# Pass 1: edge correction spread over several chunks on VectorE; pass 2: shorter start-up (padding clear and first PE step)

A Trainium2 kernel in raw Bass, reviewed for correctness before it was run.

## The reference

~~~python
import numpy as np
import jax
import jax.numpy as jnp
def _softmax(x, axis=-1):
    return jax.nn.softmax(x, axis=axis)
def _gelu(x):
    return jax.nn.gelu(x, approximate=True)
def _silu(x):
    return jax.nn.silu(x)
def _sigmoid(x):
    return jax.nn.sigmoid(x)
def _layernorm(x, axis=-1, eps=1e-5):
    m = jnp.mean(x, axis=axis, keepdims=True)
    v = jnp.var(x, axis=axis, keepdims=True)
    return (x - m) / jnp.sqrt(v + eps)
def _scatter_add(tgt, idx, src, axis=0):
    return tgt.at[idx].add(src)
def _segment_sum(src, seg, n):
    return jax.ops.segment_sum(src, seg, n)
kernel_name = 'mk_conv_preact_d2_conv_nchw64_dcf710'
def setup_inputs(seed: int = 0):
    np.random.seed(seed)
    _w = jnp.asarray
    def _rec_inputs():
        import jax
        import jax.numpy as jnp
        _gk = jax.random.key(seed)
        x = -0.000125 + 0.9999 * jax.random.normal(jax.random.fold_in(_gk, 1), (32, 64, 128, 128), jnp.float32)
        return x
    x = _rec_inputs()
    def _L0_conv_setup():
        import jax, jax.numpy as jnp
        import numpy as np
        def dht_2d(x):
            axes = (2, 3)
            f = jnp.fft.fftn(x, axes=axes)
            ff = jnp.fft.fftn(x[..., ::-1, ::-1], axes=axes)
            result = f.real - ff.imag
            norm = jnp.sqrt(jnp.sum(result * result, axis=axes, keepdims=True))
            safe = jnp.where(norm != 0, norm, 1.0)
            return jnp.where(norm != 0, result / safe, 0.0)
        def idht_2d(X):
            n = X.shape[2] * X.shape[3]
            return dht_2d(X) / n
        def _neg_freq(a):
            return jnp.roll(jnp.flip(a, axis=(-1, -2)), shift=(1, 1), axis=(-1, -2))
        def compl_mul2d(x1, x2):
            x1n = _neg_freq(x1)
            x2n = _neg_freq(x2)
            t1 = jnp.einsum('bixy,ioxy->boxy', x1, x2 + x2n)
            t2 = jnp.einsum('bixy,ioxy->boxy', x1n, x2 - x2n)
            return 0.5 * (t1 + t2)
        key = jax.random.key(seed)
        k1, k2 = jax.random.split(key)
        B, Cin, Cout, H, W, M1, M2 = (32, 64, 64, 128, 128, 20, 20)
        scale = 1.0 / (Cin * Cout)
        x = jax.random.normal(k1, (B, Cin, H, W), dtype=jnp.float32)
        weights1 = scale * jax.random.uniform(k2, (Cin, Cout, M1, M2), dtype=jnp.float32)
        return {'x': x, 'weights1': weights1}
    _L0_conv_all = _L0_conv_setup()
    _L0_conv_in = {k: v for k, v in _L0_conv_all.items() if k in ('weights1', )}
    del _L0_conv_all
    def _L1_conv_setup():
        import jax, jax.numpy as jnp
        import numpy as np
        from jax import lax
        EPS = 1e-08
        def _depthwise_sobel(x):
            c = x.shape[1]
            kx = jnp.array([[-1.0, 0.0, 1.0], [-2.0, 0.0, 2.0], [-1.0, 0.0, 1.0]], dtype=x.dtype)
            ky = jnp.array([[1.0, 2.0, 1.0], [0.0, 0.0, 0.0], [-1.0, -2.0, -1.0]], dtype=x.dtype)
            wx = jnp.tile(kx[None, None], (c, 1, 1, 1))
            wy = jnp.tile(ky[None, None], (c, 1, 1, 1))
            dn = lax.conv_dimension_numbers(x.shape, wx.shape, ('NCHW', 'OIHW', 'NCHW'))
            gx = lax.conv_general_dilated(x, wx, window_strides=(1, 1), padding='SAME', dimension_numbers=dn, feature_group_count=c)
            gy = lax.conv_general_dilated(x, wy, window_strides=(1, 1), padding='SAME', dimension_numbers=dn, feature_group_count=c)
            return jnp.sqrt(gx * gx + gy * gy + EPS)
        key = jax.random.key(seed)
        x = jax.random.normal(key, (16, 64, 256, 256), dtype=jnp.float32)
        return {'x': x}
    _L1_conv_all = _L1_conv_setup()
    _L1_conv_in = {k: v for k, v in _L1_conv_all.items() if k in ()}
    del _L1_conv_all
    return {
        "x": x,
        "L0_conv_weights1": _L0_conv_in["weights1"],
    }
def reference(x, L0_conv_weights1):
    import jax
    import jax.numpy as jnp
    def _L0_conv_ref(x, weights1):
        import jax, jax.numpy as jnp
        import numpy as np
        def dht_2d(x):
            axes = (2, 3)
            f = jnp.fft.fftn(x, axes=axes)
            ff = jnp.fft.fftn(x[..., ::-1, ::-1], axes=axes)
            result = f.real - ff.imag
            norm = jnp.sqrt(jnp.sum(result * result, axis=axes, keepdims=True))
            safe = jnp.where(norm != 0, norm, 1.0)
            return jnp.where(norm != 0, result / safe, 0.0)
        def idht_2d(X):
            n = X.shape[2] * X.shape[3]
            return dht_2d(X) / n
        def _neg_freq(a):
            return jnp.roll(jnp.flip(a, axis=(-1, -2)), shift=(1, 1), axis=(-1, -2))
        def compl_mul2d(x1, x2):
            x1n = _neg_freq(x1)
            x2n = _neg_freq(x2)
            t1 = jnp.einsum('bixy,ioxy->boxy', x1, x2 + x2n)
            t2 = jnp.einsum('bixy,ioxy->boxy', x1n, x2 - x2n)
            return 0.5 * (t1 + t2)
        B, _, H, W = x.shape
        Cout = weights1.shape[1]
        M1, M2 = (weights1.shape[2], weights1.shape[3])
        x_ht = dht_2d(x)
        out_modes = compl_mul2d(x_ht[:, :, :M1, :M2], weights1)
        out_ht = jnp.zeros((B, Cout, H, W), dtype=x.dtype)
        out_ht = out_ht.at[:, :, :M1, :M2].set(out_modes)
        return idht_2d(out_ht)
    def _L1_conv_ref(x):
        import jax, jax.numpy as jnp
        import numpy as np
        from jax import lax
        EPS = 1e-08
        def _depthwise_sobel(x):
            c = x.shape[1]
            kx = jnp.array([[-1.0, 0.0, 1.0], [-2.0, 0.0, 2.0], [-1.0, 0.0, 1.0]], dtype=x.dtype)
            ky = jnp.array([[1.0, 2.0, 1.0], [0.0, 0.0, 0.0], [-1.0, -2.0, -1.0]], dtype=x.dtype)
            wx = jnp.tile(kx[None, None], (c, 1, 1, 1))
            wy = jnp.tile(ky[None, None], (c, 1, 1, 1))
            dn = lax.conv_dimension_numbers(x.shape, wx.shape, ('NCHW', 'OIHW', 'NCHW'))
            gx = lax.conv_general_dilated(x, wx, window_strides=(1, 1), padding='SAME', dimension_numbers=dn, feature_group_count=c)
            gy = lax.conv_general_dilated(x, wy, window_strides=(1, 1), padding='SAME', dimension_numbers=dn, feature_group_count=c)
            return jnp.sqrt(gx * gx + gy * gy + EPS)
        return _depthwise_sobel(x)
    def _gn(v, G=32, eps=1e-5):
        B_, C_, H_, W_ = v.shape
        g = v.reshape(B_, G, C_ // G, H_, W_)
        m = jnp.mean(g, axis=(2, 3, 4), keepdims=True)
        s = jnp.var(g, axis=(2, 3, 4), keepdims=True)
        return ((g - m) / jnp.sqrt(s + eps)).reshape(v.shape)
    def _ln_c(v, eps=1e-6):
        m = jnp.mean(v, axis=1, keepdims=True)
        s = jnp.var(v, axis=1, keepdims=True)
        return (v - m) / jnp.sqrt(s + eps)
    def _ln_t(v, eps=1e-5):
        m = jnp.mean(v, axis=-1, keepdims=True)
        s = jnp.var(v, axis=-1, keepdims=True)
        return (v - m) / jnp.sqrt(s + eps)
    def _to_tokens(v):
        B_, C_, H_, W_ = v.shape
        return v.reshape(B_, C_, H_ * W_).transpose(0, 2, 1)
    def _from_tokens(t, like):
        B_, C_, H_, W_ = like.shape
        return t.transpose(0, 2, 1).reshape(B_, C_, H_, W_)
    x = x + _L0_conv_ref(_gn(x), L0_conv_weights1)
    x = x + _L1_conv_ref(_gn(x))
    return x
_drawn_inputs = setup_inputs
def setup_inputs(seed=0):
    import zlib
    import numpy as np
    out = dict(_drawn_inputs(seed))
    spreads = {}
    factors = {}
    for name, (base, spread) in spreads.items():
        noise = np.random.default_rng([zlib.crc32(name.encode()), seed]).standard_normal(out[name].shape)
        drawn = base * np.exp(spread * noise) if base else spread * noise
        out[name] = jnp.asarray(drawn.astype(out[name].dtype))
    for name, factor in factors.items():
        out[name] = (out[name] * factor).astype(out[name].dtype)
    return out
~~~

## The kernel before

This version passed the check below.

Parts that the change does not touch are left out, as marked.

~~~python
from contextlib import ExitStack
import concourse.bass as bass
import concourse.mybir as mybir
import numpy as np
FP32 = mybir.dt.float32
FP32R = mybir.dt.float32r
ALU = mybir.AluOpType
ACT = mybir.ActivationFunctionType
AX = mybir.AxisListType
B, C, H, W = 32, 64, 128, 128
MODES = 20
NPIX = H * W
PLANES = B * C
TILE = 128
TILES = PLANES // TILE
CHUNK = 16
CHUNKS = TILE // CHUNK
NCHUNK = PLANES // CHUNK
SLOTS = 4
T_BANKS = 3
HALF = 8
NB = 2 * MODES + 1
MM = MODES * MODES
SPLIT = 12
WCH = 8
PIECES = C // WCH
DVE_SCALED = 9
WIDE = 8
GPL = 2
PITCH = 64
TGRP = (NB + 3) // 4
COEF_STEP = 0
T_STEP = 10
STEPS = TILE // HALF
HI_ACT = 7
RIGHT = 66
XSTEPS = SLOTS * CHUNK // HALF
EPS_NORM = 1e-5
EPS_SOBEL = 1e-8
SMALL = ["s1", "diffs", "s2", "mu", "tmp", "arg", "root", "scale", "new1", "new2", "isneg", "ms00", "m2",
         "xy", "var"]
MATS = ["flip", "flip2_neg", "flip_half", "flip2_neghalf", "smooth", "smooth_neg", "diff",
# ... lines 43 to 87 left out
def build(nc, x, weights, mats_d, first_d, second_d, out):
# ... lines 89 to 92 left out
    with keep:
        def sb(ctx, name, shape, dt=FP32):
            return ctx.enter_context(nc.sbuf_tensor(name, shape, dt))
        def ps(ctx, name, shape):
            words = int(np.prod(shape[1:]))
            flat = ctx.enter_context(nc.psum_tensor(name, [128, -(-words // 512) * 512], FP32))
# ... lines 99 to 101 left out
        def sem(name):
            return keep.enter_context(nc.semaphore(name))
# ... lines 104 to 128 left out
        pass2(nc, sb, ps, sem, mat, x_p, out_p, mats, xpad, modes, group_rows(rows), corner, mscale, x_in)
def group_rows(rows):
    return rows[:].rearrange("p a t n -> p (a t n)")[:, 0:2 * PLANES // GPL].rearrange("p (a n) -> p a n", a=2)
def x_of(xpad, r):
# ... lines 133 to 152 left out
def pass1(nc, ps, sem, mat, x_p, w_i, mats, first, xbuf, modes, rows, late, small, bufs, wmix, w_in,
          mats_d, first_d, second_d):
    ctx = ExitStack()
    with ctx:
# ... lines 157 to 187 left out
        HALVES = 2 * CHUNKS
        block = ctx.enter_context(nc.Block())
        def over_tiles(eng, tile):
# ... lines 191 to 194 left out
            tile(TILES - 1, 1)
        def is_first(i):
            return isinstance(i, int) and i == 0
        def is_last(i):
# ... lines 199 to 202 left out
        def _(sp):
# ... lines 204 to 219 left out
            sp.wait_ge(summed, TILES * HALVES + 2)
            sp.wait_ge(fold_done, TILES * CHUNKS)
            sp.wait_ge(pe_mirror, TILES * HALVES + 2)
            weights(1)
            weights(2)
            sp.wait_ge(tile_done, TILES)
            weights(3)
            sp.wait_ge(pe_second, TILES + 2)
# ... lines 228 to 230 left out
        def _(pool):
            for part in (x_hi, x_lo):
                nc.gpsimd.memset(part[:, :, :, 0:RIGHT:RIGHT - 1].bitcast(FP32), 0.0).then_inc(padded, 1)
            def fold(i, k):
                pool.wait_ge(mirrored, i * HALVES + 2 * k + 4)
                if not (is_first(i) and k < 2):
                    pool.wait_ge(chunk_done, i * CHUNKS + k - 1)
                p = prod[:, k % 2]
                nc.gpsimd.tensor_tensor(folded[:, k % 2], p[:, :, 0:32], p[:, :, 32:64], ALU.add).then_inc(fold_done, 1)
            def tile(i, par):
                for k in range(CHUNKS):
                    for g in range(2):
# ... lines 243 to 246 left out
                    if k:
                        fold(i, k - 1)
                    elif not is_first(i):
                        fold(i - 1, CHUNKS - 1)
            over_tiles(pool, tile)
            fold(TILES - 1, CHUNKS - 1)
        @block.tensor
        def _(pe):
# ... lines 255 to 257 left out
            pe.wait_ge(padded, 2)
            pe.sem_inc(pe_second, 2)
            pe.sem_inc(pe_mirror, 2)
            per_chunk = -(-NB // (CHUNKS - 1))
            def second_axis(i, par, k):
                if k == 0:
                    pe.wait_ge(first_out, (i + 1) * HALVES + T_BANKS)
                    pe.wait_ge(modes_out, i + 1)
                    if i:
                        stats(i - 1)
                edge = 2 * SPLIT
                for t in range(per_chunk * k, min(per_chunk * (k + 1), NB)):
                    j = t if t <= MODES else t - MODES
                    lo, hi = max(2 * j - 1, 0), min(2 * j + 2, 2 * MODES)
                    for bank, (a, b) in enumerate(((lo, min(hi, edge)), (max(lo, edge), hi))):
                        if a >= b:
                            continue
                        skip = a - (2 * j - 1)
                        for c in range(2):
                            side = slice(64 * c, 64 * (c + 1))
                            mm = nc.tensor.matmul(
                                r_ps[bank][side, (a - edge * bank) * MODES:(b - edge * bank) * MODES],
                                tmodes[:, par, t, side], second[:, t, skip * MODES:(skip + b - a) * MODES],
                                start=t == (0, SPLIT)[bank], stop=t == NB - 1, skip_group_check=True)
                if k == CHUNKS - 2:
                    mm.then_inc(pe_second, 1)
            def edges(i, par):
                pe.wait_ge(edge_in, (i + 1) * CHUNKS)
                pe.wait_ge(edge_muled, i + 2)
                for a, flip in enumerate(("flip_half", "flip2_neghalf")):
                    mm = nc.tensor.matmul(edge_ps[:, a], mat(flip), edge[:, par, :, :, a],
                                          start=a == 0, stop=True, skip_group_check=True)
                mm.then_inc(pe_edge, 1)
            def stats(i):
                pe.wait_ge(tile_done, i + 1)
                for a in range(2):
                    mm = nc.tensor.matmul(stat_ps[:, a, i:i + 1], rows[:, a, i, :], mat("ones")[:, 0:1],
                                          start=True, stop=True, skip_group_check=True)
                mm.then_inc(stats_pe, 1)
            def first_axis(i, k, g):
                n = i * HALVES + 2 * k + g
                pe.wait_ge(first_out, n + 1)
                for p in range(HALF):
                    for c in range(2):
# ... lines 302 to 305 left out
            def mirror(i, k, g):
                pe.wait_ge(mirrored, i * HALVES + 2 * k + g + 1)
                pe.wait_ge(lo_ready, i * HALVES + 2 * k + g + 1)
                for n, part in enumerate((x_hi, x_lo)):
                    nc.tensor.matmul(z_ps[g][:], flips[:, 0, :], part[:, g, :, 2:66],
                                     start=n == 0, stop=False)
                    mm = nc.tensor.matmul(z_ps[g][:], flips[:, 1, :], part[:, g, :, 0:64],
                                          start=False, stop=n == 1)
                mm.then_inc(pe_mirror, 1)
            def tile(i, par):
                for k in range(CHUNKS):
                    pe.wait_ge(x_in[k % SLOTS], arrived(i, k))
                    first_axis(i, k, 0)
                    first_axis(i, k, 1)
                    if not is_first(i) and k < CHUNKS - 1:
                        second_axis(i - 1, 1 - par, k)
                    mirror(i, k, 0)
                    mirror(i, k, 1)
                    if k == 1 and not is_first(i):
                        edges(i - 1, 1 - par)
            for i in range(TILES):
                tile(i, i % 2)
            edges(TILES - 1, 1)
            for k in range(CHUNKS - 1):
                second_axis(TILES - 1, 1, k)
            pe.wait_ge(modes_out, TILES + 1)
            stats(TILES - 1)
        @block.scalar
        def _(act):
            act.sem_inc(first_out, T_BANKS)
            act.sem_inc(modes_out, 1)
            def high(i, k, g):
                act.wait_ge(x_in[k % SLOTS], arrived(i, k))
                act.wait_ge(pe_mirror, i * HALVES + 2 * k + g + 1)
                nc.scalar.activation(x_hi[:, g, :, 1:65], xbuf[:, k % SLOTS, HALF * g:HALF * (g + 1), 64:],
                                     ACT.Copy).then_inc(hi_ready, 1)
            def copy_modes(i):
                act.wait_ge(pe_second, i + 3)
                na, nb = SPLIT, MODES - SPLIT
                for dst, which in ((modes, 0), (late, 1)):
                    d = dst[:, bass.ds(i, 1), :].rearrange("p t (a b) -> p (t a) b", b=MODES)
                    ra = r_ps[0][:, 0:na * 2 * MODES].rearrange("p (a v b) -> p a v b", v=2, b=MODES)
                    rb = r_ps[1][:, 0:nb * 2 * MODES].rearrange("p (a v b) -> p a v b", v=2, b=MODES)
                    nc.scalar.activation(d[:, 0:na, :], ra[:, :, which, :], ACT.Copy)
                    last = nc.scalar.activation(d[:, na:, :], rb[:, :, which, :], ACT.Copy)
                last.then_inc(modes_out, 1)
            def tile(i, par):
                act.wait_ge(pe_second, i + 1)
                act.wait_ge(edge_muled, i + 1)
                if is_first(i):
                    high(i, 0, 0)
                for k in range(CHUNKS):
                    for g in range(2):
                        if g == 0:
                            high(i, k, 1)
                        elif k < CHUNKS - 1:
                            high(i, k + 1, 0)
                        elif not is_last(i):
                            high(i + 1, 0, 0)
                        if g == 0:
                            nc.scalar.activation(edge[:, par, CHUNK * k:CHUNK * (k + 1)],
                                                 xbuf[:, k % SLOTS].rearrange("p n (b a) -> p n b a", b=2)
                                                 [:, :, :, 0:64:63], ACT.Copy).then_inc(edge_in, 1)
                        act.wait_ge(summed, i * HALVES + 2 * k + g + 1)
                        nc.scalar.activation(square[:, g], xbuf[:, k % SLOTS, HALF * g:HALF * (g + 1), :],
                                             ACT.Square).then_inc(squared, 1)
                        act.wait_ge(pe_first, i * HALVES + 2 * k + g + 1)
                        p0 = CHUNK * k + HALF * g
                        nc.scalar.activation(tmodes[:, par, :, p0:p0 + HALF].rearrange("w t p -> w p t"),
                                             t_ps[(i * HALVES + 2 * k + g) % T_BANKS][:, :, 0:NB], ACT.Copy)\
                            .then_inc(first_out, 1)
                if not is_first(i):
                    copy_modes(i - 1)
            for i in range(TILES):
                tile(i, i % 2)
            copy_modes(TILES - 1)
        @block.vector
        def _(dve):
            dve.sem_inc(mirrored, 2)
            dve.sem_inc(edge_muled, 2)
            dve.sem_inc(summed, 2)
            dve.wait_ge(consts_in, 32)
            nc.vector.tensor_copy(flips[:, 0, :], mat("flip")).then_inc(flips_ready, 1)
            nc.vector.tensor_copy(flips[:, 1, :], mat("flip2_neg")).then_inc(flips_ready, 1)
            def edges(i, par):
                dve.wait_ge(pe_edge, i + 1)
                for a in range(2):
                    mul = nc.vector.tensor_tensor(edge_prod[:, :, :, a], edge[:, par, :, :, a],
                                                  edge_ps[:, a], ALU.mult)
                mul.then_inc(edge_muled, 1)
                dve.wait_ge(edge_muled, i + 3)
                nc.vector.tensor_reduce(edge_sum[:], edge_prod[:].rearrange("p n b a -> p n (b a)"),
                                        axis=AX.X, op=ALU.add).then_inc(edge_summed, 1)
                dve.wait_ge(edge_summed, i + 1)
                dve.wait_ge(chunk_done, (i + 1) * CHUNKS)
                row = rows[:, 0, bass.ds(i, 1), :]
                nc.vector.tensor_tensor(row, row, edge_sum[:].unsqueeze(1), ALU.add).then_inc(tile_done, 1)
            def sums(i, k):
                dve.wait_ge(fold_done, i * CHUNKS + k + 1)
                nc.vector.tensor_reduce(rows[:, 0, bass.ds(i, 1), CHUNK * k:CHUNK * (k + 1)],
                                        folded[:, k % 2], axis=AX.X, op=ALU.add).then_inc(chunk_done, 1)
            def tile(i, par):
                for k in range(CHUNKS):
                    slot = k % SLOTS
                    xs = xbuf[:, slot]
                    for g in range(2):
                        dve.wait_ge(squared, i * HALVES + 2 * k + g + 1)
                        p0 = CHUNK * k + HALF * g
                        nc.vector.tensor_reduce(rows[:, 1, bass.ds(i, 1), p0:p0 + HALF], square[:, g],
                                                axis=AX.X, op=ALU.add).then_inc(summed, 1)
                        dve.wait_ge(pe_mirror, i * HALVES + 2 * k + g + 3)
                        if g == 0 and not (is_first(i) and k < 2):
                            dve.wait_ge(fold_done, i * CHUNKS + k - 1)
                        nc.vector.tensor_tensor(prod[:, k % 2, HALF * g:HALF * (g + 1), 0:64],
                                                xs[:, HALF * g:HALF * (g + 1), 0:64][:, :, ::-1],
                                                z_ps[g][:], ALU.mult).then_inc(mirrored, 1)
                    if k:
                        sums(i, k - 1)
                    elif not is_first(i):
                        sums(i - 1, CHUNKS - 1)
                    if k == 2 and not is_first(i):
                        edges(i - 1, 1 - par)
            over_tiles(dve, tile)
            sums(TILES - 1, CHUNKS - 1)
            edges(TILES - 1, 1)
            dve.wait_ge(stats_pe, TILES)
            for a, name in enumerate(("diffs", "s2")):
                nc.vector.tensor_copy(small[:, SMALL.index(name), :], stat_ps[:, a])
def halves():
    n, h = MODES, MODES // 2
    return [((slice(1, h), slice(0, 1)), (slice(n - 1, h, -1), slice(0, 1))),
            ((slice(1, h), slice(1, n)), (slice(n - 1, h, -1), slice(n - 1, 0, -1))),
            ((slice(0, h + 1, h), slice(1, h)), (slice(0, h + 1, h), slice(n - 1, h, -1)))]
def mirrors():
    n, h = MODES, MODES // 2
    both = slice(0, h + 1, h)
    back = [((slice(h + 1, n), slice(0, 1)), (slice(h - 1, 0, -1), slice(0, 1))),
            ((slice(h + 1, n), slice(1, n)), (slice(h - 1, 0, -1), slice(n - 1, 0, -1))),
            ((both, slice(h + 1, n)), (both, slice(h - 1, 0, -1)))]
    return [(d, m, 1.0) for d, m in halves()] + [(d, m, -1.0) for d, m in back] + [((both, both), (both, both), 1.0)]
def mix(nc, sb, ps, sem, mat, x_p, x_all, xpad, modes, rows, late, small, wmix, w_in, mean1, corner, mscale, x_in):
    ctx = ExitStack()
    with ctx:
        H = MODES // 2
        BANKS = 4
# ... lines 451 to 489 left out
        RECTS = 12
        GROUPS = len(groups)
# ... lines 492 to 517 left out
        def flip(scaled_copy, n):
# ... lines 519 to 522 left out
            return last
        def part(eng, q, upper):
            src = grid[C * q:C * (q + 1)]
            half = slice(C * upper, C * (upper + 1))
# ... lines 527 to 540 left out
        def _(pool):
            P = nc.gpsimd
# ... lines 543 to 550 left out
            pool.wait_ge(act_scaled, 1)
            part(P, 0, 0).then_inc(parted_pool, 1)
            pool.wait_ge(parted_pool, 1)
            weights(3)
            pool.wait_ge(pool_flipped, 2)
            for b, (starts, n, last) in enumerate(batches):
                evicted(pool, last)
                for a in starts:
                    k = slice(a * MODES, (a + n) * MODES)
                    P.tensor_tensor(late[:, :, k], modes[:, :, k], late[:, :, k], ALU.mult).then_inc(m_late, 1)
        @block.tensor
        def _(pe):
# ... lines 563 to 578 left out
            for n in range(GROUPS):
                if n >= BANKS:
                    pe.wait_ge(act_out if n % 2 == 0 else dve_out, (n - BANKS) // 2 + 1)
                for j in range(len(groups[n])):
                    for h in range(2):
# ... lines 584 to 643 left out
        def _(dve):
# ... lines 645 to 649 left out
            V = nc.vector
# ... lines 651 to 676 left out
            part(V, 0, 1)
            part(V, 1, 1).then_inc(parted_dve, 1)
            def scaled_copy(dst, src, sign):
                return V.tensor_scalar(dst, src, sign, None, ALU.mult)
            dve.wait_ge(w_in[7], 16)
            flip(scaled_copy, 7).then_inc(flipped, 1)
            def reduce_batch(b):
# ... lines 684 to 687 left out
                for h, a in enumerate(starts):
                    dve.wait_ge(m_late, 2 * b + h + 1)
                    V.tensor_reduce(partial[:, 1, 2 * b + h, :], late[:, :, a * MODES:(a + n) * MODES],
                                    axis=AX.X, op=ALU.add).then_inc(reduced_late, 1)
            todo = 0
            for n in range(1, GROUPS, 2):
# ... lines 694 to 713 left out
            link(V.tensor_tensor(xy, xy, scale, ALU.mult))
            link(V.scalar_tensor_tensor(new1, ms00, float(NPIX), s1, ALU.mult, ALU.add))
            link(V.tensor_tensor(m2, m2, scale, ALU.mult))
            link(V.tensor_tensor(m2, m2, scale, ALU.mult))
            link(V.scalar_tensor_tensor(new2, xy, 2.0, s2, ALU.mult, ALU.add))
            link(V.scalar_tensor_tensor(new2, m2, float(NPIX), new2, ALU.mult, ALU.add))
            dve.sem_inc(sums_ready, 1)
            dve.wait_ge(paired, 2)
            link(V.tensor_scalar(mean1[:], pair_ps[:, 0, :], 1.0 / (2 * NPIX), None, ALU.mult))
            link(V.tensor_tensor(tmp, mean1[:], mean1[:], ALU.mult))
            link(V.scalar_tensor_tensor(var, pair_ps[:, 1, :], 1.0 / (2 * NPIX), tmp, ALU.mult, ALU.subtract))
            link(V.tensor_scalar(var, var, 0.0, EPS_NORM, ALU.max, ALU.add))
            link(V.reciprocal(var, var))
            link(V.tensor_tensor(corner[:], ms00, mean1[:], ALU.subtract))
            for n in range(2 * TILES // WIDE):
# ... lines 729 to 732 left out
                shape = [128, WIDE, TILE // GPL]
                V.tensor_tensor(diag[:, n % 2], mat("ident")[:, 0:128:GPL].unsqueeze(1).to_broadcast(shape),
                                value.unsqueeze(2).to_broadcast(shape), ALU.mult).then_inc(diag_ready, 1)
def pass2(nc, sb, ps, sem, mat, x_p, out_p, mats, xpad, modes, groups, corner, mscale, x_in):
    ctx = ExitStack()
    with ctx:
        coef = sb(ctx, "coef", [128, NB, 2, PITCH])
        coef_t = sb(ctx, "coef_t", [128, 2, TILE, PITCH])
        v_sb = sb(ctx, "v_sb", [128, 2, HALF // 2, W])
        pairs = sb(ctx, "pairs", [128, 2, HALF, W + 2])
        p_hi = sb(ctx, "p_hi", [128, 2, HALF, W + 2], FP32R)
        p_lo = sb(ctx, "p_lo", [128, 2, HALF, W + 2], FP32R)
        stencil = sb(ctx, "stencil", [128, 3, 128], FP32R)
        gx2 = sb(ctx, "gx2", [128, 2, 512])
        v_ps = ps(ctx, "v_ps", [128, 2, 4, W])
        t_ps = v_ps[:, 0]
        y_ps = ps(ctx, "y_ps", [128, 2, HALF // 2, W])
        g_ps = [ps(ctx, f"g_ps{h}", [128, 2, 4, W]) for h in range(2)]
        tile0_ps = [g_ps[0][:, 0], g_ps[0][:, 1], g_ps[1][:, 0], g_ps[1][:, 1], y_ps[:, 0], y_ps[:, 1]]
        stored = [sem(f"p2_stored{s}") for s in range(XSTEPS)]
        setup = sem("p2_setup")
        cleared = sem("p2_cleared")
        padded = sem("p2_padded")
        paired = sem("p2_paired")
        tile0_out = sem("p2_tile0_out")
        tile0_act = sem("p2_tile0_act")
        coef_main = sem("p2_coef_main")
        coef_ready = sem("p2_coef_ready")
        pe_t = sem("p2_pe_t")
        coef_out = sem("p2_coef_out")
        pe_v = sem("p2_pe_v")
        v_out = sem("p2_v_out")
        pe_y = sem("p2_pe_y")
        centred = sem("p2_centred")
        hi_ready = sem("p2_hi_ready")
        lo_ready = sem("p2_lo_ready")
        pe_across = sem("p2_pe_across")
# ... lines 770 to 775 left out
        PSTEPS = 2 * STEPS
        PERIOD = 2 * PSTEPS
        PAIRS = TILES // 2
        ALL = TILES * STEPS
# ... lines 780 to 783 left out
        def at(i, r):
            return i * PERIOD + r
        def before(i, r, n):
            return at(i, r) < n
        def beyond(i, r):
            return at(i, r) >= ALL
        def pair_of(i, r):
            return i * (PERIOD // PSTEPS) + r // PSTEPS
        def group(i, r):
            g = r % PSTEPS - T_STEP
            return g if 0 <= g < TGRP and not beyond(i, r - r % PSTEPS + PSTEPS) else None
        def group_planes(i, r, q, k):
            return (pair_of(i, r) * 2 + q) * (TILE // GPL) + r % PSTEPS * 2 + k
        @block.sync
        def _(sp):
            def store(t, r):
                for q in range(2):
                    sp.wait_ge(finished[q], t * PSTEPS + r + 1)
                    sp.dma_start(out_p[:, planes_of(t, r, q), :], x_of(xpad, r % XSTEPS)[:, 4 * q:4 * q + 4, :])\
                        .then_inc(stored[r % XSTEPS], 16)
            def load_next(t, r):
                sp.wait_ge(stored[r % XSTEPS], (t * (PSTEPS // XSTEPS) + r // XSTEPS + 1) * 32)
                u = r + XSTEPS
                load_step(sp, xpad, x_p, t + u // PSTEPS, u % PSTEPS, x_in[r % XSTEPS])
            for n in range(ALL):
                store(n // PSTEPS, n % PSTEPS)
                if n + XSTEPS < ALL:
                    load_next(n // PSTEPS, n % PSTEPS)
            for slot in range(XSTEPS):
                sp.wait_ge(stored[slot], ALL // XSTEPS * 32)
        @block.gpsimd
        def _(pool):
            for par in range(2):
                nc.gpsimd.memset(coef_t[:, par, :, NB:PITCH], 0.0).then_inc(cleared, 1)
            nc.gpsimd.memset(xpad[:, :, :, 0:W + 2:W + 1], 0.0).then_inc(padded, 1)
            def neighbours(i, r):
                pool.wait_ge(centred, at(i, r) + 1)
                plane = xpad[:, r % XSTEPS]
                nc.gpsimd.tensor_tensor(pairs[:, r % 2, :, 0:W + 1], plane[:, :, 0:W + 1], plane[:, :, 1:W + 2],
                                        ALU.add).then_inc(paired, 1)
            def low(i, r):
                pool.wait_ge(hi_ready, at(i, r) + 1)
                nc.gpsimd.tensor_tensor(p_lo[:, r % 2, :, 0:W + 1], pairs[:, r % 2, :, 0:W + 1],
                                        p_hi[:, r % 2, :, 0:W + 1].bitcast(FP32), ALU.subtract).then_inc(lo_ready, 1)
            def step(i, r):
                if not beyond(i, r + 1):
                    low(i, r + 1)
                if not beyond(i, r + 3):
                    pool.wait_ge(lo_ready, at(i, r) + 2)
                    neighbours(i, r + 3)
# ... lines 834 to 841 left out
        def _(pe):
            def transposes(i, r, g):
# ... lines 844 to 846 left out
                pe.wait_ge(v_out, at(i, r) + 5)
                for j in range(4 * g, min(4 * g + 4, NB)):
                    mm = nc.tensor.transpose(t_ps[:, j - 4 * g, :], coef[:, j].rearrange("p q k -> p (q k)"), mat("ident"))
                mm.then_inc(pe_t, 1)
            def second_axis(i, r, after_group=None):
                if after_group is not None:
                    pe.wait_ge(coef_out, (pair_of(i, r) + 1) * TGRP + after_group + 1)
                if not before(i, r, 1):
                    pe.wait_ge(v_out, at(i, r))
                for m in range(2):
# ... lines 857 to 863 left out
                mm.then_inc(pe_v, 1)
            def first_axis(i, r):
                pe.wait_ge(v_out, at(i, r) + 1)
                if not before(i, r, 1):
                    pe.wait_ge(centred, at(i, r))
                for e in range(2):
                    k = slice(64 * e, 64 * e + NB)
                    mm = nc.tensor.matmul(y_ps[:, e], mat("basis")[k, :], v_sb[k, r % 2], start=True, stop=True)
                mm.then_inc(pe_y, 1)
            SMOOTH, SMOOTH_NEG, DIFF = range(3)
            def direction(i, r, h, axis, taps):
                todo = [(p, m, o) for m, o in taps for p in (p_hi, p_lo)]
                for n, (p, m, o) in enumerate(todo):
                    mm = nc.tensor.matmul(g_ps[h][:, axis], stencil[:, m, :],
                                          p[:, r % 2, 4 * h:4 * h + 4, o:o + W],
                                          start=n == 0, stop=n == len(todo) - 1)
                return mm
            def across(i, r, h):
                if not before(i, r, 1):
                    pe.wait_ge(squared_across, at(i, r) * 2 + h - 1)
                direction(i, r, h, 0, [(SMOOTH_NEG, 0), (SMOOTH, 1)]).then_inc(pe_across, 1)
            def down(i, r, h):
                if not before(i, r, 1):
                    pe.wait_ge(finished[h], at(i, r))
                direction(i, r, h, 1, [(DIFF, 0), (DIFF, 1)]).then_inc(pe_down, 1)
            pe.wait_ge(coef_ready, 2)
            for g in range(TGRP):
                if g >= len(tile0_ps):
                    pe.wait_ge((tile0_out, tile0_act)[g % 2], (g - len(tile0_ps)) // 2 + 1)
                for j in range(4 * g, min(4 * g + 4, NB)):
                    mm = nc.tensor.transpose(tile0_ps[g % len(tile0_ps)][:, j - 4 * g, :],
                                             coef[:, j].rearrange("p q k -> p (q k)"), mat("ident"))
                mm.then_inc(pe_t, 1)
            pe.wait_ge(coef_out, TGRP)
            second_axis(0, 0)
            second_axis(0, 1)
            pe.wait_ge(setup, 1)
            first_axis(0, 0)
            second_axis(0, 2)
            first_axis(0, 1)
            second_axis(0, 3)
            first_axis(0, 2)
            def step(i, r):
                if not beyond(i, r + 4):
                    second_axis(i, r + 4, group(i, r - 1) if r else None)
                if not beyond(i, r + 3):
                    first_axis(i, r + 3)
                pe.wait_ge(lo_ready, at(i, r) + 1)
                across(i, r, 0)
                across(i, r, 1)
                if group(i, r) is not None:
                    transposes(i, r, group(i, r))
                down(i, r, 0)
                down(i, r, 1)
            over_steps(step)
        @block.scalar
        def _(act):
            def high(i, r):
                act.wait_ge(paired, at(i, r) + 1)
                if not before(i, r, 2):
                    act.wait_ge(pe_down, at(i, r) * 2 - 2)
                nc.scalar.activation(p_hi[:, r % 2, :, 0:W + 1], pairs[:, r % 2, :, 0:W + 1], ACT.Copy).then_inc(hi_ready, 1)
            def copy_v(i, r):
                act.wait_ge(pe_v, at(i, r) + 1)
                if not before(i, r, 2):
                    act.wait_ge(pe_y, at(i, r) - 1)
                nc.scalar.activation(v_sb[:, r % 2].rearrange("p (q m) w -> p q m w", q=2), v_ps[:, :, 0:2],
                                     ACT.Copy).then_inc(v_out, 1)
            def square_across(i, r, h):
                act.wait_ge(pe_across, at(i, r) * 2 + h + 1)
                if not before(i, r, 1):
                    act.wait_ge(added, at(i, r) * 2 + h - 1)
                nc.scalar.activation(gx2[:, h], g_ps[h][:, 0].rearrange("p n w -> p (n w)"), ACT.Square)\
# ... lines 937 to 941 left out
            def roots(i, r, h):
                act.wait_ge(added, at(i, r) * 2 + h + 1)
                for k in range(2):
                    f = g_ps[h][:, 1, 2 * k:2 * k + 2]
                    a = nc.scalar.activation(f, f, ACT.Sqrt, bias=EPS_SOBEL,
                                             scale=groups[:, 0, bass.ds(group_planes(i, r, h, k), 1)])
                a.then_inc(rooted, 1)
            def coefficients(t, part, q):
                n = MODES
                m = modes[:, bass.ds(2 * t + q, 1), :].rearrange("p t (a b) -> p (t a) b", b=n)
                c0, c1, s1 = slice(0, n), slice(1, n + 1), slice(n + 1, 2 * n + 1)
                plus, minus = (mscale[:, a, bass.ds(2 * t + q, 1)] for a in range(2))
                if part == 0:
                    nc.scalar.activation(coef[:, c0, q, c0], m, ACT.Copy, scale=plus).then_inc(coef_main, 1)
                elif part == 1:
                    nc.scalar.activation(coef[:, n + 1:2 * n, q, n + 1:2 * n], m[:, 1:, 1:], ACT.Copy, scale=minus)
                elif part == 2:
# ... lines 959 to 961 left out
            def corners(t):
                act.wait_ge(coef_main, t * 2 + 2)
                nc.scalar.activation(coef[:, 0, :, 0], corner[:, bass.ds(2 * t, 2)], ACT.Copy).then_inc(coef_ready, 1)
            for part in range(4):
                coefficients(0, part, 1)
# ... lines 967 to 996 left out
        def _(dve):
            V = nc.vector
# ... lines 999 to 1004 left out
            def centre(i, r):
                dve.wait_ge(pe_y, at(i, r) + 1)
                dve.wait_ge(x_in[r % XSTEPS], (i * (PERIOD // XSTEPS) + r // XSTEPS + 1) * 32)
                xs = x_of(xpad, r).rearrange("p (k q) w -> p q k w", q=2)
                V.tensor_tensor(xs, xs, y_ps[:], ALU.add).then_inc(centred, 1)
            def add(i, r, h):
                dve.wait_ge(squared_across, at(i, r) * 2 + h + 1)
                dve.wait_ge(squared_down, at(i, r) * 2 + h + 1)
                f = g_ps[h][:, 1].rearrange("p n w -> p (n w)")
                V.tensor_tensor(f, gx2[:, h], f, ALU.add).then_inc(added, 1)
            def coefficients(part):
                n = MODES
                m = modes[:, 0, :].rearrange("p (a b) -> p a b", b=n)
                c0, c1, s1 = slice(0, n), slice(1, n + 1), slice(n + 1, 2 * n + 1)
                if part == 0:
                    V.tensor_scalar(coef[:, c0, 0, c0], m, mscale[:, 0, 0:1], None, ALU.mult).then_inc(coef_main, 1)
                elif part == 1:
                    V.tensor_scalar(coef[:, n + 1:2 * n, 0, n + 1:2 * n], m[:, 1:, 1:], mscale[:, 1, 0:1], None, ALU.mult)
                elif part == 2:
                    V.tensor_scalar(coef[:, s1, 0, c1], m, mscale[:, 1, 0:1], None, ALU.mult)
                else:
                    V.tensor_scalar(coef[:, c1, 0, s1], m, mscale[:, 1, 0:1], None, ALU.mult)
                    dve.wait_ge(coef_main, 2)
                    V.tensor_copy(coef[:, 0, :, 0], corner[:, 0:2]).then_inc(coef_ready, 1)
            def finish(i, r, h):
                dve.wait_ge(rooted, at(i, r) * 2 + h + 1)
                for k in range(2):
                    xs = x_of(xpad, r)[:, 4 * h + 2 * k:4 * h + 2 * k + 2, :]
                    v = V.scalar_tensor_tensor(xs, xs, groups[:, 1, bass.ds(group_planes(i, r, h, k), 1)],
                                               g_ps[h][:, 1, 2 * k:2 * k + 2], ALU.add, ALU.add)
                v.then_inc(finished[h], 1)
            n = MODES
            for js, ks in ((slice(0, n + 1), n), (0, slice(n + 1, NB)), (n, slice(0, n)),
                           (slice(n + 1, NB), 0), (slice(n + 1, 2 * n), 2 * n), (2 * n, slice(n + 1, NB))):
                V.memset(coef[:, js, :, ks], 0.0)
            for part in range(4):
                coefficients(part)
            for n, m in enumerate(("smooth", "smooth_neg", "diff")):
                copied = V.tensor_copy(stencil[:, n, :], mat(m))
            copied.then_inc(setup, 1)
            for g in range(0, TGRP, 2):
                dve.wait_ge(pe_t, g + 1)
                n = min(4, NB - 4 * g)
                V.tensor_copy(coef_t[:, 0, :, 4 * g:4 * g + n].rearrange("k p j -> k j p"),
                              tile0_ps[g % len(tile0_ps)][:, 0:n, :]).then_inc(tile0_out, 1)
            dve.wait_ge(cleared, 2)
            dve.wait_ge(tile0_act, TGRP // 2)
            dve.wait_ge(tile0_out, TGRP - TGRP // 2)
            dve.sem_inc(coef_out, TGRP)
            centre(0, 0)
            centre(0, 1)
            centre(0, 2)
            def step(i, r):
                if not before(i, r, 1):
                    finish(i, r - 1, 0)
                    finish(i, r - 1, 1)
                if not beyond(i, r + 3):
                    centre(i, r + 3)
                if group(i, r) is not None:
                    copy_coef(i, r, group(i, r))
                add(i, r, 0)
                add(i, r, 1)
            over_steps(step)
            finish(ALL // PERIOD - 1, PERIOD - 1, 0)
            finish(ALL // PERIOD - 1, PERIOD - 1, 1)
def kernel(x, L0_conv_weights1):
# ... lines 1071 to 1074 left out
    aps = {k: nc.dram_tensor(k, v.shape, mybir.dt.from_np(v.dtype), kind="ExternalInput").ap()
           for k, v in arrays.items()}
    out = nc.dram_tensor("out", (B, C, H, W), FP32, kind="ExternalOutput").ap()
# ... lines 1078 to 1081 left out
~~~

## The change

The edge correction of the previous tile ran as one block of four VectorE instructions in chunk 2 of the next tile, with two waits on its own results. It is now split into four parts, one per chunk from 2 to 5, so that each result is ready before its reader is issued; `edge_muled` counts both multiplies. In pass 2 the GpSimd clear of the unused columns of `coef_t` is dropped, because those columns only feed rows that the next matmul skips. At the first step the PE runs the stencil matmuls before `first_axis(0, 3)`, so they no longer wait for the third centring.

~~~diff
--- before.py
+++ after.py
@@ -282,9 +282,9 @@
                 if k == CHUNKS - 2:
                     mm.then_inc(pe_second, 1)
             def edges(i, par):
                 pe.wait_ge(edge_in, (i + 1) * CHUNKS)
-                pe.wait_ge(edge_muled, i + 2)
+                pe.wait_ge(edge_muled, 2 * i + 4)
                 for a, flip in enumerate(("flip_half", "flip2_neghalf")):
                     mm = nc.tensor.matmul(edge_ps[:, a], mat(flip), edge[:, par, :, :, a],
                                           start=a == 0, stop=True, skip_group_check=True)
                 mm.then_inc(pe_edge, 1)
@@ -350,9 +350,9 @@
                     last = nc.scalar.activation(d[:, na:, :], rb[:, :, which, :], ACT.Copy)
                 last.then_inc(modes_out, 1)
             def tile(i, par):
                 act.wait_ge(pe_second, i + 1)
-                act.wait_ge(edge_muled, i + 1)
+                act.wait_ge(edge_muled, 2 * i + 2)
                 if is_first(i):
                     high(i, 0, 0)
                 for k in range(CHUNKS):
                     for g in range(2):
@@ -381,26 +381,28 @@
             copy_modes(TILES - 1)
         @block.vector
         def _(dve):
             dve.sem_inc(mirrored, 2)
-            dve.sem_inc(edge_muled, 2)
+            dve.sem_inc(edge_muled, 4)
             dve.sem_inc(summed, 2)
             dve.wait_ge(consts_in, 32)
             nc.vector.tensor_copy(flips[:, 0, :], mat("flip")).then_inc(flips_ready, 1)
             nc.vector.tensor_copy(flips[:, 1, :], mat("flip2_neg")).then_inc(flips_ready, 1)
-            def edges(i, par):
-                dve.wait_ge(pe_edge, i + 1)
-                for a in range(2):
-                    mul = nc.vector.tensor_tensor(edge_prod[:, :, :, a], edge[:, par, :, :, a],
-                                                  edge_ps[:, a], ALU.mult)
-                mul.then_inc(edge_muled, 1)
-                dve.wait_ge(edge_muled, i + 3)
-                nc.vector.tensor_reduce(edge_sum[:], edge_prod[:].rearrange("p n b a -> p n (b a)"),
-                                        axis=AX.X, op=ALU.add).then_inc(edge_summed, 1)
-                dve.wait_ge(edge_summed, i + 1)
-                dve.wait_ge(chunk_done, (i + 1) * CHUNKS)
-                row = rows[:, 0, bass.ds(i, 1), :]
-                nc.vector.tensor_tensor(row, row, edge_sum[:].unsqueeze(1), ALU.add).then_inc(tile_done, 1)
+            def edges(i, par, part):
+                if part < 2:
+                    if part == 0:
+                        dve.wait_ge(pe_edge, i + 1)
+                    nc.vector.tensor_tensor(edge_prod[:, :, :, part], edge[:, par, :, :, part],
+                                            edge_ps[:, part], ALU.mult).then_inc(edge_muled, 1)
+                elif part == 2:
+                    dve.wait_ge(edge_muled, 2 * i + 6)
+                    nc.vector.tensor_reduce(edge_sum[:], edge_prod[:].rearrange("p n b a -> p n (b a)"),
+                                            axis=AX.X, op=ALU.add).then_inc(edge_summed, 1)
+                else:
+                    dve.wait_ge(edge_summed, i + 1)
+                    dve.wait_ge(chunk_done, (i + 1) * CHUNKS)
+                    row = rows[:, 0, bass.ds(i, 1), :]
+                    nc.vector.tensor_tensor(row, row, edge_sum[:].unsqueeze(1), ALU.add).then_inc(tile_done, 1)
             def sums(i, k):
                 dve.wait_ge(fold_done, i * CHUNKS + k + 1)
                 nc.vector.tensor_reduce(rows[:, 0, bass.ds(i, 1), CHUNK * k:CHUNK * (k + 1)],
                                         folded[:, k % 2], axis=AX.X, op=ALU.add).then_inc(chunk_done, 1)
@@ -422,13 +424,14 @@
                     if k:
                         sums(i, k - 1)
                     elif not is_first(i):
                         sums(i - 1, CHUNKS - 1)
-                    if k == 2 and not is_first(i):
-                        edges(i - 1, 1 - par)
+                    if 2 <= k < 6 and not is_first(i):
+                        edges(i - 1, 1 - par, k - 2)
             over_tiles(dve, tile)
             sums(TILES - 1, CHUNKS - 1)
-            edges(TILES - 1, 1)
+            for part in range(4):
+                edges(TILES - 1, 1, part)
             dve.wait_ge(stats_pe, TILES)
             for a, name in enumerate(("diffs", "s2")):
                 nc.vector.tensor_copy(small[:, SMALL.index(name), :], stat_ps[:, a])
 def halves():
@@ -750,9 +753,8 @@
         g_ps = [ps(ctx, f"g_ps{h}", [128, 2, 4, W]) for h in range(2)]
         tile0_ps = [g_ps[0][:, 0], g_ps[0][:, 1], g_ps[1][:, 0], g_ps[1][:, 1], y_ps[:, 0], y_ps[:, 1]]
         stored = [sem(f"p2_stored{s}") for s in range(XSTEPS)]
         setup = sem("p2_setup")
-        cleared = sem("p2_cleared")
         padded = sem("p2_padded")
         paired = sem("p2_paired")
         tile0_out = sem("p2_tile0_out")
         tile0_act = sem("p2_tile0_act")
@@ -812,10 +814,8 @@
             for slot in range(XSTEPS):
                 sp.wait_ge(stored[slot], ALL // XSTEPS * 32)
         @block.gpsimd
         def _(pool):
-            for par in range(2):
-                nc.gpsimd.memset(coef_t[:, par, :, NB:PITCH], 0.0).then_inc(cleared, 1)
             nc.gpsimd.memset(xpad[:, :, :, 0:W + 2:W + 1], 0.0).then_inc(padded, 1)
             def neighbours(i, r):
                 pool.wait_ge(centred, at(i, r) + 1)
                 plane = xpad[:, r % XSTEPS]
@@ -905,17 +905,19 @@
             first_axis(0, 2)
             def step(i, r):
                 if not beyond(i, r + 4):
                     second_axis(i, r + 4, group(i, r - 1) if r else None)
-                if not beyond(i, r + 3):
+                if not beyond(i, r + 3) and not before(i, r, 1):
                     first_axis(i, r + 3)
                 pe.wait_ge(lo_ready, at(i, r) + 1)
                 across(i, r, 0)
                 across(i, r, 1)
                 if group(i, r) is not None:
                     transposes(i, r, group(i, r))
                 down(i, r, 0)
                 down(i, r, 1)
+                if before(i, r, 1):
+                    first_axis(i, r + 3)
             over_steps(step)
         @block.scalar
         def _(act):
             def high(i, r):
@@ -1046,9 +1048,8 @@
                 dve.wait_ge(pe_t, g + 1)
                 n = min(4, NB - 4 * g)
                 V.tensor_copy(coef_t[:, 0, :, 4 * g:4 * g + n].rearrange("k p j -> k j p"),
                               tile0_ps[g % len(tile0_ps)][:, 0:n, :]).then_inc(tile0_out, 1)
-            dve.wait_ge(cleared, 2)
             dve.wait_ge(tile0_act, TGRP // 2)
             dve.wait_ge(tile0_out, TGRP - TGRP // 2)
             dve.sem_inc(coef_out, TGRP)
             centre(0, 0)
~~~

## The check

The check is the build for the chip, then a run in the instruction-level simulator with its race detector on. The run must end, and the outputs must be finite and agree with the reference within bounds. The ways it can end:

A. it passes
B. a data race: two accesses to the same memory (SBUF, PSUM or DRAM) that nothing orders, a PSUM bank conflict among them
C. a semaphore race: a wait that different increments can meet, or an increment or clear that is not ordered with a wait and can change what the wait sees
D. deadlock or hang: instructions wait on each other for ever, whether the build finds the cycle, the simulator stops, or the run times out
E. NaN or inf turns up in an output or on the way
F. wrong values: finite, but they differ from the reference by more than the check allows
G. a read of memory that was never written or still holds another tile's data, or an access out of bounds
H. the build refuses the kernel: no space, an operand or instruction that the hardware rules do not allow, or a check of the builder such as low-precision accumulation
I. the chip stops the program with an error

## The review, before the run

**`edge_muled` counts.** The start value is 4 and each tile adds 2, all from VectorE in program order.
- PE `edges(i)` waits `2 * i + 4`, which means the muls of tiles 0..i-1 are done. That frees `edge_ps`. For i=0 the start value meets it; for i=15 it needs 34 = 4 + 2·15.
- ACT `tile(i)` waits `2 * i + 2` = 4 + 2(i-1), so tiles up to i-2 are done. They were the last users of `edge[:, par]`.
- VectorE part 2 waits `2 * i + 6` = 4 + 2(i+1), so both muls of this tile are done.

Each wait is the old one rescaled. One engine makes every increment, the start value first and then its multiplies in program order, so here no other increment can meet a wait.

**Same-engine hazards.** The Trainium skill's VectorE page says program order alone does not make a read after write safe.
- `edge_prod` to the reduce is guarded by `edge_muled`.
- `edge_sum` to the row add is guarded by `edge_summed, i + 1`.
- The row add after `sums` is guarded by `chunk_done, (i + 1) * CHUNKS`; `sums(i - 1, CHUNKS - 1)` runs at k=0.
- The next tile's write of `edge_prod` follows the `edge_summed` wait.

**Later `tile_done`.** It now comes at k=5 of the next tile. PE reads it through `stats(i-2)` at k=0 of PE tile i. The matching part 3 sits in VectorE tile i-1, which needs only PE, ACT and Pool work of tile i-1, so there is no cycle. ACT's wait at tile i needs muls at k=2 and k=3 of VectorE tile i-1, also upstream. In the tail, `edges(TILES - 1, 1, part)` runs all four parts after `sums`, so `tile_done` reaches 16 for SP's `weights(3)` and the last `stats`.

**Symbolic index.** VectorE tiles seem to run through a device loop in `over_tiles`. `2 * i + 6` puts the constant on the left, where the earlier code wrote `i * HALVES`. This should build; it is a small risk.

**PE reorder, step 0.** `second_axis(0, 4)` still comes first and needs `v_out` 4. `across(0, 0)` then needs `lo_ready` 1, which goes back to `hi_ready` 1, `paired` 1 and `centred` 1; none of these needs the fourth `pe_y`. `down(0, 0)` has no wait at step 0. `first_axis(0, 3)` then needs `v_out` 4 and `centred` 3, both reachable.

VectorE `centre(0, 3)` waits for `pe_y` 4 and thereby delays `add(0, 0, h)`, but PE does not need that add before issuing `first_axis(0, 3)`. Step 1's `first_axis(0, 4)` waits `centred` 4, which follows. `first_axis(0, 3)` is issued exactly once.

**PSUM at step 0.** `g_ps` was scratch for the tile 0 transposes. `pe.wait_ge(coef_out, TGRP)` follows VectorE's waits on `tile0_act` and `tile0_out`, so evacuation is ordered without `centred`. `y_ps` keeps its `centred` guard.

**Dropped clear, the least trusted place.** `second_axis` is partly hidden. It must fill all 128 rows of `v_ps`, since `copy_v` reads them all, so its stationary operand includes columns NB:PITCH of `coef_t`. These give rows 41..63 and 105..127. `first_axis` reads `v_sb[k, r % 2]` with `k = slice(64 * e, 64 * e + NB)`, so those rows never reach `y_ps`.

The remaining question is whether never-written NaN appears on the way. `coef_t` takes 64 KiB starting roughly 21 KiB into the area that pass 1 and mix used. The visible pass 1 buffers come to roughly 110 KiB, likely fully written with finite fp32 data.

There is also a precedent: the transposes read `coef[:, j]` including k=41..63, which no visible line of pass 2 writes, and that version passed. Nothing in pass 2 writes the pad, so no race arises there. The visible wait on `cleared` is gone with the semaphore. `padded` is a separate semaphore for the `xpad` clear.

**Numerics.** The arithmetic that reaches the output is unchanged.

Chances: A 87%, B 2%, C 1%, D 2%, E 3%, F 1%, G 2%, H 2%, I 0%.

Forecast: A

## The result

The version read memory that it had not written, or went out of bounds.

~~~text
RuntimeError: Attempt to read data for sbuf tensor coef_t (id: 31) accessed memory that's potentially conflicting with
  - late (line 95, 
~~~

## The repair

A later version passed the same check. Against the failing version:

~~~diff
--- before.py
+++ after.py
@@ -748,18 +748,19 @@
         stencil = sb(ctx, "stencil", [128, 3, 128], FP32R)
         gx2 = sb(ctx, "gx2", [128, 2, 512])
         v_ps = ps(ctx, "v_ps", [128, 2, 4, W])
         t_ps = v_ps[:, 0]
         y_ps = ps(ctx, "y_ps", [128, 2, HALF // 2, W])
         g_ps = [ps(ctx, f"g_ps{h}", [128, 2, 4, W]) for h in range(2)]
         tile0_ps = [g_ps[0][:, 0], g_ps[0][:, 1], g_ps[1][:, 0], g_ps[1][:, 1], y_ps[:, 0], y_ps[:, 1]]
         stored = [sem(f"p2_stored{s}") for s in range(XSTEPS)]
         setup = sem("p2_setup")
+        cleared = sem("p2_cleared")
         padded = sem("p2_padded")
         paired = sem("p2_paired")
         tile0_out = sem("p2_tile0_out")
         tile0_act = sem("p2_tile0_act")
         coef_main = sem("p2_coef_main")
         coef_ready = sem("p2_coef_ready")
         pe_t = sem("p2_pe_t")
         coef_out = sem("p2_coef_out")
         pe_v = sem("p2_pe_v")
@@ -809,29 +810,34 @@
                 load_step(sp, xpad, x_p, t + u // PSTEPS, u % PSTEPS, x_in[r % XSTEPS])
             for n in range(ALL):
                 store(n // PSTEPS, n % PSTEPS)
                 if n + XSTEPS < ALL:
                     load_next(n // PSTEPS, n % PSTEPS)
             for slot in range(XSTEPS):
                 sp.wait_ge(stored[slot], ALL // XSTEPS * 32)
         @block.gpsimd
         def _(pool):
+            nc.gpsimd.memset(coef_t[:, 0, :, NB:PITCH], 0.0).then_inc(cleared, 1)
             nc.gpsimd.memset(xpad[:, :, :, 0:W + 2:W + 1], 0.0).then_inc(padded, 1)
             def neighbours(i, r):
                 pool.wait_ge(centred, at(i, r) + 1)
                 plane = xpad[:, r % XSTEPS]
                 nc.gpsimd.tensor_tensor(pairs[:, r % 2, :, 0:W + 1], plane[:, :, 0:W + 1], plane[:, :, 1:W + 2],
                                         ALU.add).then_inc(paired, 1)
             def low(i, r):
                 pool.wait_ge(hi_ready, at(i, r) + 1)
                 nc.gpsimd.tensor_tensor(p_lo[:, r % 2, :, 0:W + 1], pairs[:, r % 2, :, 0:W + 1],
                                         p_hi[:, r % 2, :, 0:W + 1].bitcast(FP32), ALU.subtract).then_inc(lo_ready, 1)
+            def clear(n):
+                nc.gpsimd.memset(coef_t[:, 1, 32 * n:32 * (n + 1), NB:PITCH], 0.0).then_inc(cleared, 1)
             def step(i, r):
+                if 1 <= at(i, r) <= 4:
+                    clear(at(i, r) - 1)
                 if not beyond(i, r + 1):
                     low(i, r + 1)
                 if not beyond(i, r + 3):
                     pool.wait_ge(lo_ready, at(i, r) + 2)
                     neighbours(i, r + 3)
             pool.wait_ge(padded, 1)
             neighbours(0, 0)
             low(0, 0)
             neighbours(0, 1)
@@ -847,18 +853,20 @@
                 pe.wait_ge(v_out, at(i, r) + 5)
                 for j in range(4 * g, min(4 * g + 4, NB)):
                     mm = nc.tensor.transpose(t_ps[:, j - 4 * g, :], coef[:, j].rearrange("p q k -> p (q k)"), mat("ident"))
                 mm.then_inc(pe_t, 1)
             def second_axis(i, r, after_group=None):
                 if after_group is not None:
                     pe.wait_ge(coef_out, (pair_of(i, r) + 1) * TGRP + after_group + 1)
                 if not before(i, r, 1):
                     pe.wait_ge(v_out, at(i, r))
+                if at(i, r) == PSTEPS:
+                    pe.wait_ge(cleared, 5)
                 for m in range(2):
                     p0 = r % PSTEPS * 4 + 2 * m
                     for q in range(2):
                         k = slice(64 * q, 64 * q + NB)
                         mm = nc.tensor.matmul(
                             v_ps[:, q, m, :],
                             coef_t[k, r // PSTEPS % 2, p0:p0 + 2, :].rearrange("k p j -> k (p j)"),
                             mat("basis")[k, :], start=True, stop=True)
                 mm.then_inc(pe_v, 1)
@@ -1043,18 +1051,19 @@
                 coefficients(part)
             for n, m in enumerate(("smooth", "smooth_neg", "diff")):
                 copied = V.tensor_copy(stencil[:, n, :], mat(m))
             copied.then_inc(setup, 1)
             for g in range(0, TGRP, 2):
                 dve.wait_ge(pe_t, g + 1)
                 n = min(4, NB - 4 * g)
                 V.tensor_copy(coef_t[:, 0, :, 4 * g:4 * g + n].rearrange("k p j -> k j p"),
                               tile0_ps[g % len(tile0_ps)][:, 0:n, :]).then_inc(tile0_out, 1)
+            dve.wait_ge(cleared, 1)
             dve.wait_ge(tile0_act, TGRP // 2)
             dve.wait_ge(tile0_out, TGRP - TGRP // 2)
             dve.sem_inc(coef_out, TGRP)
             centre(0, 0)
             centre(0, 1)
             centre(0, 2)
             def step(i, r):
                 if not before(i, r, 1):
                     finish(i, r - 1, 0)
~~~

## Which parts matter

Each of these was run through the same check:

- only the part of the repair at lines 757 to 757 (from `padded = sem("p2_padded")`) of the failing version: read memory that it had not written, or went out of bounds, as before
- the repair without its part at lines 818 to 818 (from `nc.gpsimd.memset(xpad[:, :, :, 0:W + 2:W + 1], 0.0).then_inc(padded, 1`) of the failing version: deadlocked ("DeadlockException: Deadlock detected! / simulate(): machine quiescent with 42 timeline(s) still parked — deadlock: /   core 0 I-11758: parked on SemWait { wait: SyncWait { sync_type: semaphore, id: 194, ant_name: Some("p2_finished0"), wait_mode: sem_ge_imm, wait_value: Some(1), wait_reg: None }, receive_overhead_ns: 0 }")
- the repair without its part at lines 828 to 829 (from `def step(i, r):`) of the failing version: deadlocked ("DeadlockException: Deadlock detected! / simulate(): machine quiescent with 22 timeline(s) still parked — deadlock: /   core 0 I-11954: parked on SemWait { wait: SyncWait { sync_type: semaphore, id: 194, ant_name: Some("p2_finished0"), wait_mode: sem_ge_imm, wait_value: Some(29), wait_reg: None }, receive_overhead_ns: 0 }")
- the repair without its part at lines 856 to 856 (from `for m in range(2):`) of the failing version: passed the check
- the repair without its part at lines 1052 to 1052 (from `dve.wait_ge(tile0_act, TGRP // 2)`) of the failing version: failed with a data race ("RaceCondition: Single-core race (core 0) / READ(coef_t) without proper synchronization with prior op WRITE(coef_t) which is Pool instruction #419, but this READ is only synchronized with Pool instructions through #418. / Prior Instruction I-13535 :  PL Memset out=[dt.float32@coef_t_set+41:[[16384, 128], [64, 128], [1, 23]]] mode=Const constant=0  update:S[p2_cleared]++1")

## Why

The change deletes `nc.gpsimd.memset(coef_t[:, par, :, NB:PITCH], 0.0)`. As far as the shown lines go, this was the only writer of the last columns of `coef_t`.

`NB` is 41 and `PITCH` is 64. The start-up copies write `coef_t[:, 0, :, 4 * g:4 * g + n]` for g from 0 to 10 (ACT's share is inferred from the `tile0_act` count). The last group has n = 1, so columns 0 to 40 are covered. Columns 41 to 63 of every plane, 23 of them, are left unwritten.

The reader takes them all the same. `second_axis`, printed in the repair, uses `coef_t[k, r // PSTEPS % 2, p0:p0 + 2, :].rearrange("k p j -> k (p j)")` as stationary operand. That is two planes of 64 columns, and positions 41 to 63 and 105 to 127 are padding.

`late` is passed to `pass1` and `mix` but not to `pass2`. The message shows that bytes under `coef_t` had been `late`'s. Without the memset they still count as `late`'s, and the simulator refuses the read. Its "line 95" is, by count, the `sbuf_tensor` line in `sb`. The first reader in code order is `second_axis(0, 0)` on parity 0. The cut-off message does not name the instruction.

**What the repair does.** The runs with one part removed separate its pieces.

- `nc.gpsimd.memset(coef_t[:, 0, :, NB:PITCH], 0.0)` and `dve.wait_ge(cleared, 1)` belong together. PE waits `coef_out, TGRP`, which VectorE adds after that wait. Without the wait, the run reports a race between a read of `coef_t` and a Pool memset at offset 41 with shape `[64, 128], [1, 23]`: the parity 0 padding.
- Without that memset the run deadlocks. VectorE's `dve.wait_ge(cleared, 1)` stands before `centre(0, 0)`. Pool's `neighbours(0, 0)`, which waits `centred` 1, stands before the steps that call `clear`. VectorE waits for Pool and Pool for VectorE. The printed waiter, `p2_finished0` at 1, is SP's first store, downstream of both.
- `clear(n)` zeroes parity 1 in four pieces of 32 planes. Without them `cleared` stays at 1, and PE's `pe.wait_ge(cleared, 5)` is never met. That wait falls where `at(i, r)` is `PSTEPS`, 32, reached from step 28 as `second_axis(i, r + 4)`. Steps 0 to 27 finish and SP waits for 29, as printed. The run shows an unmet count. It does not test leaving parity 1 uncleared, which is not run; by the shown code the same kind of read would follow.
- `pe.wait_ge(cleared, 5)` is not needed for the check: the repair passes without it. In code order Pool issues the clears in steps 1 to 4, and PE's `lo_ready` waits of later steps already cover them.
- `cleared = sem("p2_cleared")` alone changes nothing.

The repair is a real write before the read, not a relaxed check. It changes no value that reaches the output through the shown lines, since `first_axis` reads only `64 * e` to `64 * e + NB`.

The split of `edges` in pass 1, the `edge_muled` counts and the moved `first_axis` have nothing to do with the failure. The repair leaves them as they are, and the repaired version passes.

**Not settled.** The transposes read `coef[:, j]`, whose columns 41 to 63 no shown line of `pass2` writes, yet the earlier and the repaired versions passed. Left-out lines may write them, or their bytes may raise no objection. The message is also cut after `late`, so other tensors may be listed.

## On a chip

By the shown code only the checker objects: the TensorE page of the Trainium skill gives a matmul as `lhsT.T @ rhs`, so each stationary column feeds only its own output row. Stale padding would fill rows 41 to 63 and 105 to 127 of `v_ps`, which `copy_v` moves and `first_axis` never reads. No chip run is shown.

## The review in hindsight

The review named the right place, "Dropped clear, the least trusted place", and worked out correctly that the matmul reads columns NB:PITCH and that the resulting rows never reach `y_ps`. It then closed the doubt on the wrong question: "whether never-written NaN appears on the way", answered with "fully written with finite fp32 data". That data belonged to other tensors. For this matmul's read of `coef_t` the simulator refuses bytes that still belong to an earlier tensor whether they are finite or not, so the overlap with pass 1 buffers that the review counted out was evidence for the fault.

The shown code was enough to make this the leading risk, though the stationary operand itself was in left-out lines and had to be inferred. `pass2` does not receive `late`, `coef_t` is allocated anew with `sb(ctx, "coef_t", ...)`, and no remaining shown line writes columns 41 to 63.

The precedent of `coef[:, j]` was taken as support although the words "no visible line" left its writer open. The memset and its wait ahead of `coef_out` were the clearer hint: they ordered a write before exactly this read. Letter G got 2%.

The analysis of `edge_muled`, `tile_done` and the moved `first_axis` was right, as the repaired version keeps them and passes.

## What to carry to other kernels

When a change drops a clear of padding, list the columns that some remaining line writes and compare them with the full extent of every read, operands whose results are thrown away included. Finite leftovers from an earlier tensor do not make such a read acceptable to the simulator: ask who owns the bytes, not only what they hold. A clear that stays also needs an ordering path to its reader, and the clear must not be queued behind anything that depends on what the waiting engine does after its wait; runs above gave a race without the wait and a deadlock when the only clears left were queued behind such work.
